# A change to a kernel

A Trainium2 kernel in Tile for eight cores. Each change is traced through the code before it is run; then its result is given, and at the end why.

## The inputs

From the reference program:

~~~python
kernel_name = 'mk_metaformer_d1_conv_nhwc512_7bcb44'
~~~

The reference program's inputs, by name, type and shape, before any split over the cores:

~~~text
x: bfloat16 [64, 14, 14, 512]
L0_conv_Wu: bfloat16 [512, 1024]
L0_conv_bu: bfloat16 [1024]
L0_conv_Wv: bfloat16 [512, 1024]
L0_conv_bv: bfloat16 [1024]
L0_conv_Wo: bfloat16 [1024, 512]
L0_conv_bo: bfloat16 [512]
L0_conv_rpe_pos_w: bfloat16 [2, 512]
L0_conv_rpe_pos_b: bfloat16 [512]
L0_conv_rpe_w1: bfloat16 [512, 512]
L0_conv_rpe_b1: bfloat16 [512]
L0_conv_rpe_w2: bfloat16 [512, 512]
L0_conv_rpe_b2: bfloat16 [512]
L0_conv_rpe_w3: bfloat16 [512, 512]
L0_conv_rpe_b3: bfloat16 [512]
L0_conv_rpe_out_w: bfloat16 [512, 1024]
L0_conv_rpe_out_b: bfloat16 [1024]
L0_ffn_fc1_w: bfloat16 [2048, 512]
L0_ffn_fc1_b: bfloat16 [2048]
L0_ffn_fc2_w: bfloat16 [256, 2048]
L0_ffn_fc2_b: bfloat16 [256]
~~~

## The kernel

This version passes the check below.

~~~python
from contextlib import ExitStack
import numpy as np
import ml_dtypes
import concourse.tile as tile
from concourse import bass, mybir
from concourse.kernels.custom_comms.mesh import (
    tile_mesh_allgather_device,
    tile_mesh_alltoall_device,
)
from concourse.libnrt import (
    PhysicalAddress,
    get_dma_mask_from_physical,
    logical_to_physical_core_id,
)
BF = mybir.dt.bfloat16
F32 = mybir.dt.float32
AF = mybir.ActivationFunctionType
OP = mybir.AluOpType
GROUPS = [list(range(8))]
ALL = ("core_a", "core_b", "hbm")
NPOS = 92
TOK = 1568
NT = 7
NP = 112
NS = 5
def rank_on_chip(arm, r):
    return logical_to_physical_core_id(
        arm.logical - arm.logical % 8 + r, arm.node_id_4, trn_type="TRN2"
    )
def input_shard_spec():
    return {
        "x": (ALL, None, None, None),
        "L0_ffn_fc1_w": (ALL, None),
        "L0_ffn_fc2_w": (None, ALL),
    }
def _consts():
    ident = np.eye(128, dtype=np.float32)
    sel = np.zeros((128, 128), np.float32)
    sel[:64, :64] = np.eye(64)
    sel[64:, 64:] = np.eye(64)
    half = 0.5 * ident
    neg = -0.5 * ident
    n, m = 256, 512
    pos = np.linspace(0.0, 1.0, m, dtype=np.float32) * np.float32(n - 1)
    i0 = np.clip(np.floor(pos).astype(np.int32), 0, n - 2)
    w = pos - i0.astype(np.float32)
    interp = np.zeros((m, n), np.float32)
    interp[np.arange(m), i0] += 1.0 - w
    interp[np.arange(m), i0 + 1] += w
    interp = interp.reshape(4, 128, 256).transpose(1, 0, 2).reshape(128, 1024)
    mats = np.concatenate([ident, sel, half, neg, interp], axis=1)
    q = np.minimum(np.arange(8 * NPOS), 27 * 27 - 1)
    yy, xx = 13 - q // 27, 13 - q % 27
    post = np.stack([yy, xx, np.ones_like(yy)]).astype(np.float32)
    gam = (0.999 ** (np.abs(yy) + np.abs(xx))).astype(np.float32)
    return (
        mats.astype(ml_dtypes.bfloat16),
        post.astype(ml_dtypes.bfloat16),
        gam.reshape(8 * NPOS, 1),
    )
def kernel(tc: tile.TileContext, ins: dict, outs: list) -> None:
    nc = tc.nc
    out = outs[0]
    ins = {k: v[tuple(slice(None) for _ in v.shape)] for k, v in ins.items()}
    out = out[:, :, :, :]
    mats, post, gam = _consts()
    mats_d = nc.inline_tensor(mats, name="c_mats")
    post_d = nc.inline_tensor(post, name="c_post")
    gam_d = nc.inline_tensor(gam, name="c_gam")
    A_d = nc.dram_tensor("a_all", (8 * NPOS, 128), BF)
    W_d = nc.dram_tensor("w_all", (8, 128, 1024), BF)
    with (
        tc.tile_pool(name="cst", bufs=1) as cst,
        tc.tile_pool(name="reg", bufs=1) as reg,
        tc.tile_pool(name="wk", bufs=2) as wk,
        ExitStack() as psum,
        tc.manual_schedule(engines={mybir.EngineType.PE}),
    ):
        pp = psum.enter_context(tc.tile_pool(name="ps", bufs=3, space=bass.MemoryType.PSUM))
        pp1 = psum.enter_context(tc.tile_pool(name="ps1", bufs=2, space=bass.MemoryType.PSUM))
        def bank(name):
            return pp1.tile([128, 512], F32, name=name, tag="bank")
        def bank16(name):
            return pp1.tile([128, 1024], BF, name=name, tag="bank")
        def bank2(name):
            return pp.tile([128, 2, 512], F32, name=name, tag="bank2")
        XNT, WU, WV, U, T, VS, VA = np.cumsum(
            [0, 12544, 8192, 8192, 25088, 75264, 32768]
        ).tolist()
        def at(shape, dt, off, name):
            return reg.tile(shape, dt, name=name, offset=int(off))
        mm = nc.tensor.matmul
        mhalf = cst.tile([128, 2], F32, name="mhalf")
        nc.gpsimd.memset(mhalf[:], -0.5)
        halfs = cst.tile([1, 128], BF, name="halfs")
        nc.vector.memset(halfs[:], 0.5)
        idle = cst.tile([128, 512], BF, name="idle")
        nc.vector.memset(idle[:], 0.0)
        def keep_busy(n):
            pw_ = bank("idle_ps")
            for _ in range(n):
                mm(pw_[:], lhsT=idle[:, 0:128], rhs=idle[:], start=True, stop=True)
        pid = nc.sync.partition_id()
        mat = cst.tile([128, 1536], BF, name="mat")
        ident, sel = mat[:, 0:128], mat[:, 128:256]
        halfI, negI = mat[:, 256:384], mat[:, 384:512]
        interp = mat[:, 512:1536].rearrange("p (k c) -> p k c", k=4)
        x_sb = at([NP, NT, 2, 512], BF, VA, "x_sb")
        xv = ins["x"].flatten().rearrange("(t p e c) -> p t e c", t=NT, p=NP, e=2)
        posT = cst.tile([3, NPOS], BF, name="posT")
        gamt = cst.tile([NPOS, 1], F32, name="gamt")
        pw = at([3, 512], BF, T + 56320, "pw")
        wv = at([128, 4, 1024], BF, WV, "wv")
        wu = at([128, 4, 1024], BF, WU, "wu")
        wvv = ins["L0_conv_Wv"].rearrange("(k p) f -> p k f", p=128)
        junk0 = cst.tile([1, 2], BF, name="junk0")
        nc.scalar.dma_start(out=x_sb[:, 0], in_=xv[:, 0])
        nc.sync.dma_start(out=x_sb[:, 1], in_=xv[:, 1])
        nc.scalar.dma_start(out=mat[:, 0:512], in_=mats_d[:, 0:512])
        nc.scalar.dma_start(out=wv[:, 0:2], in_=wvv[:, 0:2])
        nc.scalar.dma_start(out=wv[:, 2:4], in_=wvv[:, 2:4])
        nc.scalar.activation(junk0[:], mhalf[0:1, :], AF.Silu)
        nc.sync.dma_start(out=posT[:], in_=post_d[:, bass.ds(pid * NPOS, NPOS)])
        nc.sync.dma_start(out=pw[0:2, :], in_=ins["L0_conv_rpe_pos_w"])
        nc.sync.dma_start(
            out=pw[2:3, :], in_=ins["L0_conv_rpe_pos_b"].rearrange("(o f) -> o f", o=1)
        )
        rw, rb = [], []
        for i in (1, 2, 3):
            rw.append(at([128, 4, 512], BF, T + 28672 + 4096 * (i - 1), f"rw{i}"))
            rb.append(at([NPOS, 512], BF, T + 57344 + 1024 * (i - 1), f"rb{i}"))
        row = at([128, 4, 1024], BF, T + 40960, "row")
        rob = at([NPOS, 1024], BF, T + 60416, "rob")
        def load_rw(i):
            nc.sync.dma_start(
                out=rw[i - 1][:],
                in_=ins[f"L0_conv_rpe_w{i}"].rearrange("(k p) f -> p k f", p=128),
            )
        def load_rb(i):
            nc.sync.dma_start(
                out=rb[i - 1][:], in_=ins[f"L0_conv_rpe_b{i}"].partition_broadcast(NPOS)
            )
        bvt = cst.tile([98, 1024], BF, name="bvt")
        load_rw(1)
        nc.sync.dma_start(out=x_sb[:, 2:4], in_=xv[:, 2:4])
        nc.sync.dma_start(out=bvt[:], in_=ins["L0_conv_bv"].partition_broadcast(98))
        load_rb(1)
        load_rw(2)
        load_rb(2)
        load_rw(3)
        load_rb(3)
        nc.sync.dma_start(out=x_sb[:, 4:7], in_=xv[:, 4:7])
        nc.sync.dma_start(
            out=row[:],
            in_=ins["L0_conv_rpe_out_w"].rearrange("(k p) f -> p k f", p=128),
        )
        nc.sync.dma_start(out=rob[:], in_=ins["L0_conv_rpe_out_b"].partition_broadcast(NPOS))
        nc.sync.dma_start(out=gamt[:], in_=gam_d[bass.ds(pid * NPOS, NPOS), :])
        f1 = at([128, 2, 512], BF, VA + 28672, "f1")
        nc.sync.dma_start(
            out=f1[:], in_=ins["L0_ffn_fc1_w"].rearrange("(b p) c -> p b c", p=128)
        )
        f2 = at([128, 2, 256], BF, VA + 30720, "f2")
        nc.sync.dma_start(
            out=f2[:], in_=ins["L0_ffn_fc2_w"].rearrange("(b p) h -> p b h", p=128)
        )
        nc.sync.dma_start(out=mat[:, 512:1536], in_=mats_d[:, 512:1536])
        nc.sync.dma_start(
            out=wu[:], in_=ins["L0_conv_Wu"].rearrange("(k p) f -> p k f", p=128)
        )
        brow = cst.tile([24, 128], BF, name="brow")
        nc.sync.dma_start(
            out=brow[0:8, :], in_=ins["L0_conv_bu"].rearrange("(m p) -> m p", p=128)
        )
        nc.sync.dma_start(
            out=brow[8:24, :], in_=ins["L0_ffn_fc1_b"].rearrange("(m p) -> m p", p=128)
        )
        b2 = cst.tile([1, 256], BF, name="b2")
        nc.sync.dma_start(
            out=b2[:], in_=ins["L0_ffn_fc2_b"].rearrange("(o f) -> o f", o=1)
        )
        def ln_stats(src, eps):
            stat = wk.tile([NP, 2, 6], F32, name="stat")
            mv = wk.tile([NP, 2, 4], F32, name="mv")
            for e in range(2):
                nc.vector.bn_stats(stat[:, e, :], src[:, e, :])
            for e in range(2):
                nc.vector.bn_aggr(mv[:, e, 0:2], stat[:, e, :])
            nc.vector.tensor_scalar(mv[:, :, 2], mv[:, :, 1], eps, None, OP.add)
            nc.gpsimd.tensor_tensor(mv[:, :, 2], mv[:, :, 2], mhalf[0:NP, :], OP.pow)
            return mv
        def ln_shift(mv):
            nc.vector.scalar_tensor_tensor(
                mv[:, :, 3], mv[:, :, 0], -1.0, mv[:, :, 2], OP.mult, OP.mult
            )
        xn = at([NP, NT, 2, 512], BF, VA + 14336, "xn")
        xnT = at([128, 4, TOK], BF, XNT, "xnT")
        mvs = {}
        def norm_stats(t):
            mvs[t] = ln_stats(x_sb[:, t], 1e-6)
        def norm_tile(t):
            mv = mvs[t]
            ln_shift(mv)
            nc.vector.tensor_scalar(
                xn[:, t, 0, :], x_sb[:, t, 0, :], mv[:, 0, 2:3], mv[:, 0, 3:4], OP.mult, OP.add
            )
            nc.scalar.activation(
                xn[:, t, 1, :], x_sb[:, t, 1, :], AF.Identity, bias=mv[:, 1, 3:4], scale=mv[:, 1, 2:3]
            )
        def norm_flip(t):
            tp = bank16("xtp")
            tpv = tp[:, 0:896].rearrange("p (k e n) -> p k e n", k=4, e=2)
            for e in range(2):
                for k in range(4):
                    nc.tensor.transpose(
                        tpv[:, k, e, :], xn[:, t, e, k * 128 : (k + 1) * 128], ident[0:NP, 0:NP]
                    )
            dst = xnT[:, :, t * 224 : (t + 1) * 224].rearrange("p k (n e) -> p k e n", e=2)
            nc.scalar.copy(dst, tpv)
        a_src = at([NPOS, 8, 128], BF, T + 62464, "a_src")
        def rpe_steps():
            r = bank("r0")
            mm(r[0:NPOS, :], lhsT=posT[:], rhs=pw[:], start=True, stop=True)
            yield
            rs = None
            for i in range(4):
                if rs is None:
                    rr = r[0:NPOS, :]
                else:
                    rrt = at([NPOS, 512], F32, T + 64512 + 2048 * (i % 2), "rr")
                    rr = rrt[:]
                    nc.vector.scalar_tensor_tensor(
                        rr, r[0:NPOS, :], rs[:], rb[i - 1][:], OP.mult, OP.add
                    )
                hh = at([NPOS, 512], BF, T + 68608 + 1024 * (i % 2), "hh")
                nc.vector.tensor_scalar(hh[:], rr, 0.0, None, OP.max)
                junk = at([NPOS, 512], BF, T + 70656, "junk")
                rs = wk.tile([NPOS, 1], F32, name="rs")
                nc.scalar.activation(
                    junk[:], rr, AF.Square, scale=float(512**-0.5), accum_out=rs[:]
                )
                nc.gpsimd.tensor_scalar(rs[:], rs[:], 1e-6, None, OP.add)
                nc.gpsimd.tensor_tensor(rs[:], rs[:], mhalf[0:NPOS, 0:1], OP.pow)
                yield
                tp = bank16("rtp")
                for k in range(4):
                    nc.tensor.transpose(
                        tp[:, k * NPOS : (k + 1) * NPOS],
                        hh[:, k * 128 : (k + 1) * 128],
                        ident[0:NPOS, 0:NPOS],
                    )
                hT = at([128, 4, NPOS], BF, T + 71680 + 736 * (i % 2), "hT")
                nc.vector.tensor_copy(
                    hT[:], tp[:, 0 : 4 * NPOS].rearrange("p (k n) -> p k n", k=4)
                )
                yield
                if i < 3:
                    r = bank("r")
                    for k in range(4):
                        mm(r[0:NPOS, :], lhsT=hT[:, k, :], rhs=rw[i][:, k, :], start=(k == 0), stop=(k == 3))
                    yield
            rsg = wk.tile([NPOS, 1], F32, name="rsg")
            nc.vector.tensor_tensor(rsg[:], rs[:], gamt[:], OP.mult)
            robg = at([NPOS, 1024], BF, T + 53248, "robg")
            nc.scalar.mul(robg[:], rob[:], gamt[:])
            for n in range(2):
                pa = bank("pa")
                for k in range(4):
                    mm(
                        pa[0:NPOS, :],
                        lhsT=hT[:, k, :],
                        rhs=row[:, k, n * 512 : (n + 1) * 512],
                        start=(k == 0),
                        stop=(k == 3),
                    )
                nc.vector.scalar_tensor_tensor(
                    a_src[:, 4 * n : 4 * n + 4, :].rearrange("p s c -> p (s c)"),
                    pa[0:NPOS, :],
                    rsg[:],
                    robg[:, n * 512 : (n + 1) * 512],
                    OP.mult,
                    OP.add,
                )
            tile_mesh_alltoall_device(
                tc, A_d[:, :], a_src[:], "R p S c -> S (R p) c", replica_groups=GROUPS
            )
            for i in range(7):
                src = bass.AP(
                    tensor=A_d[:, :].tensor,
                    offset=i * 27 * 128,
                    ap=[[128, 14], [27 * 128, 21], [1, 14 * 128]],
                )
                nc.sync.dma_start(
                    out=tt[i * 14 : (i + 1) * 14].rearrange("p (s q) c -> p s (q c)", s=21), in_=src
                )
            yield
        wsrc = cst.tile([128, 1024], BF, name="wsrc")
        biasT = cst.tile([128, 24], F32, name="biasT")
        def fold_ffn():
            fT = cst.tile([128, 4, 256], BF, name="fT")
            fp = bank16("fp")
            fpv = fp[:].rearrange("p (k h) -> p k h", k=4)
            for k in range(4):
                for hb in range(2):
                    nc.tensor.transpose(
                        fpv[:, k, hb * 128 : (hb + 1) * 128], f1[:, hb, k * 128 : (k + 1) * 128], ident
                    )
            nc.scalar.copy(fT[:], fpv)
            fq = bank16("fq")
            for hb in range(2):
                for ob in range(2):
                    nc.tensor.transpose(
                        fq[:, hb * 256 + ob * 128 : hb * 256 + ob * 128 + 128],
                        f2[:, ob, hb * 128 : (hb + 1) * 128],
                        ident,
                    )
            nc.scalar.mul(wsrc[:, 512:1024], fq[:, 0:512], 0.5)
            yield
            fo = bank("fo")
            for blk in range(2):
                for k in range(4):
                    mm(
                        fo[:, blk * 256 : (blk + 1) * 256],
                        lhsT=interp[:, k, blk * 128 : (blk + 1) * 128],
                        rhs=fT[:, k, :],
                        start=(k == 0),
                        stop=(k == 3),
                    )
            nc.scalar.copy(wsrc[:, 0:512], fo[:])
            yield
            biasp = bank("biasp")
            mm(biasp[:, 0:24], lhsT=brow[:], rhs=ident[0:24, 0:24], start=True, stop=True)
            nc.vector.tensor_copy(biasT[:], biasp[:, 0:24])
            yield
        v_src = at([98, 8, 2048], BF, VS, "v_src")
        v_all = at([98, 8, 2048], BF, VA, "v_all")
        vsv = v_src[:].rearrange("p s (j c) -> p s j c", j=16)
        pvs = {}
        def v_half(i):
            b, h, n = i // 4, i // 2 % 2, i % 2
            if n == 0:
                pvs[0] = bank2("pv")
            pv = pvs[0]
            for k in range(4):
                mm(
                    pv[0:98, n, :],
                    lhsT=xnT[:, k, b * 196 + h * 98 : b * 196 + h * 98 + 98],
                    rhs=wv[:, k, n * 512 : (n + 1) * 512],
                    start=(k == 0),
                    stop=(k == 3),
                )
            if n == 0:
                return
            vpre = wk.tile([98, 1024], BF, name="vpre")
            nc.vector.tensor_add(
                vpre[:], pv[0:98].rearrange("p n c -> p (n c)"), bvt[:]
            )
            nc.scalar.activation(
                vsv[:, :, b * 2 + h, :], vpre[:].rearrange("p (s c) -> p s c", s=8), AF.Silu
            )
        u = at([128, NT, 8, 224], BF, U, "u")
        def u_block(m):
            for t0, n in ((0, 4), (4, 3)):
                pu = bank2("pu")
                step = 256 if n == 4 else 288
                puv = pu[:].rearrange("p a b -> p (a b)")[:, 0 : (n - 1) * step + 224]
                puv = bass.AP(
                    tensor=puv.tensor, offset=puv.offset, ap=[puv.ap[0], [step, n], [1, 224]]
                )
                for j in range(2):
                    w = min(2, n - 2 * j)
                    lo = (t0 + 2 * j) * 224
                    for k in range(4):
                        mm(
                            puv[:, 2 * j : 2 * j + w, :],
                            lhsT=wu[:, k, m * 128 : (m + 1) * 128],
                            rhs=xnT[:, k, lo : lo + w * 224],
                            start=(k == 0),
                            stop=(k == 3),
                        )
                nc.scalar.activation(
                    u[:, t0 : t0 + n, m, :], puv, AF.Silu, bias=biasT[:, m : m + 1]
                )
        tt = at([98, 21 * 14, 128], BF, T, "tt")
        rpe = rpe_steps()
        step = lambda: next(rpe, None)
        fold = fold_ffn()
        fstep = lambda: next(fold)
        S, N, F = (
            lambda t: lambda: norm_stats(t),
            lambda t: lambda: norm_tile(t),
            lambda t: lambda: norm_flip(t),
        )
        plan = {
            0: [N(1), step],
            1: [F(1), S(2), step],
            3: [step, N(2)],
            4: [step],
            6: [F(2), step, S(3)],
            7: [step],
            8: [step],
            9: [N(3)],
            10: [F(3), step, S(4)],
            11: [step],
            12: [step, N(4)],
            14: [step, S(5)],
            15: [F(4), N(5)],
            17: [F(5), S(6)],
            19: [N(6)],
            21: [F(6)],
            24: [fstep],
            27: [fstep],
            29: [fstep],
        }
        with tc.manual_schedule(engines={mybir.EngineType.PE}):
            norm_stats(0)
            keep_busy(12)
            step()
            norm_stats(1)
            norm_tile(0)
            keep_busy(4)
            norm_flip(0)
            step()
            step()
            keep_busy(2)
            for i in range(32):
                for f in plan.get(i, ()):
                    f()
                v_half(i)
            while step():
                pass
        tile_mesh_alltoall_device(tc, v_all[:], v_src[:], replica_groups=GROUPS)
        tile_mesh_allgather_device(
            tc, W_d[:, :, :], wsrc[:], "R p f -> S R p f", replica_groups=GROUPS
        )
        psum.close()
        pp = psum.enter_context(tc.tile_pool(name="ps_b", bufs=4, space=bass.MemoryType.PSUM))
        for m in range(4):
            u_block(m)
        xr = [at([NP, 4, 2, 512], BF, WV, "xr0"), at([NP, 3, 2, 512], BF, VS + 25088, "xr1")]
        nc.sync.dma_start(out=xr[1][:], in_=xv[:, 4:7])
        nc.sync.dma_start(out=xr[0][:], in_=xv[:, 0:4])
        bot = cst.tile([NP, 512], BF, name="bot")
        nc.sync.dma_start(out=bot[:], in_=ins["L0_conv_bo"].partition_broadcast(NP))
        yc = at([128, 196, 64], BF, VS, "yc")
        vav = v_all[:].rearrange("p r (b j) -> p (r b) j", b=8)
        for g in range(16):
            pc = bank2("pc")
            pcv = pc[:, :, 0:392].rearrange("p a (c q) -> p a c q", c=2)
            for cc in range(4):
                c = 4 * g + cc
                for h in range(2):
                    for hi in range(2):
                        mm(
                            pcv[hi * 64 : (hi + 1) * 64, cc // 2, cc % 2, :],
                            lhsT=vav[:, :, h * 128 + c + 64 * hi],
                            rhs=tt[:, 98 * h : 98 * h + 196, c + 64 * hi],
                            start=(h == 0),
                            stop=(h == 1),
                        )
            dst = yc[:, :, 4 * g : 4 * g + 4].rearrange("p q (a c) -> p a c q", a=2)
            if g % 2 == 0:
                nc.vector.tensor_copy(dst, pcv)
            else:
                nc.scalar.copy(dst, pcv)
        wo = at([128, 8, 512], BF, T + 61440, "wo")
        nc.sync.dma_start(
            out=wo[:], in_=ins["L0_conv_Wo"].rearrange("(k p) f -> p k f", p=128)
        )
        wg = at([128, 8, 1024], BF, T + 45056, "wg")
        nc.sync.dma_start(out=wg[:], in_=W_d[:, :, :].rearrange("r p f -> p r f"))
        xb = at([NP, NT, 2, 512], BF, T + 26624, "xb")
        for t in range(NT):
            for e in range(2):
                nc.gpsimd.tensor_add(xb[:, t, e, :], xr[t // 4][:, t % 4, e, :], bot[:])
        yt = at([128, 64, 196], BF, T, "yt")
        for g in range(14):
            py = bank2("py")
            for a in range(2):
                pyv = py[:, a, 0:448].rearrange("p (q b) -> p q b", q=7)
                for q in range(7):
                    for hi in range(2):
                        mm(
                            pyv[hi * 64 : (hi + 1) * 64, q, :],
                            lhsT=yc[:, 195 - g * 14 - a * 7 - q, :],
                            rhs=sel[:, hi * 64 : (hi + 1) * 64],
                            start=True,
                            stop=True,
                        )
            dst = yt[:, :, g * 14 : (g + 1) * 14].rearrange("p b (a q) -> p a q b", a=2)
            src = py[:, :, 0:448].rearrange("p a (q b) -> p a q b", q=7)
            if g % 7 in (1, 3, 5):
                nc.vector.tensor_copy(dst, src)
            else:
                nc.scalar.copy(dst, src)
        y_all = at([128, 8, TOK], BF, VA, "y_all")
        tile_mesh_alltoall_device(
            tc, y_all[:], yt[:].rearrange("p (s b) q -> p s (b q)", s=8), replica_groups=GROUPS
        )
        for m in range(4, 8):
            u_block(m)
        llT = at([128, 2, 784], BF, T + 69632, "llT")
        outv = out.flatten().rearrange("(r t p f) -> t p r f", r=8, t=NT, p=NP)
        wfs, pos, tns, hTs, mvs = {}, {}, {}, {}, {}
        psum.close()
        pool_po = psum.enter_context(tc.tile_pool(name="ps_po", bufs=2, space=bass.MemoryType.PSUM))
        pool_ph = psum.enter_context(tc.tile_pool(name="ps_ph", bufs=2, space=bass.MemoryType.PSUM))
        pool_pl = psum.enter_context(tc.tile_pool(name="ps_pl", bufs=1, space=bass.MemoryType.PSUM))
        pool_pd = psum.enter_context(tc.tile_pool(name="ps_pd", bufs=1, space=bass.MemoryType.PSUM))
        def gate(t, k0=0, k1=8):
            tl = u[:, t, k0:k1]
            nc.vector.tensor_mul(tl, tl, y_all[:, k0:k1, t * 224 : (t + 1) * 224])
        def wo_half(t, e):
            zt = u[:, t].rearrange("p k (n e) -> p k e n", e=2)
            if e == 0:
                pos[t] = pool_po.tile([128, 2, 512], F32, name="po")
            po = pos[t]
            for k in range(8):
                mm(po[0:NP, e, :], lhsT=zt[:, k, e, :], rhs=wo[:, k, :], start=(k == 0), stop=(k == 7))
            if e == 0:
                return
            wf = at([NP, 2, 512], F32, T + 4096 * (t % 5), "wf")
            nc.vector.tensor_add(wf[:], po[0:NP], xb[:, t])
            mvs[t] = ln_stats(wf, 1e-5)
            wfs[t] = wf
        def norm2(t):
            wf, mv = wfs[t], mvs[t]
            tn = at([NP, 2, 512], BF, T + 20480 + 2048 * (t % 3), "tn")
            ln_shift(mv)
            for h in range(2):
                nc.vector.tensor_scalar(
                    tn[:, h, :], wf[:, h, :], mv[:, h, 2:3], mv[:, h, 3:4], OP.mult, OP.add
                )
            nc.gpsimd.tensor_add(wf[:], wf[:], tn[:])
            tns[t] = tn
        def ll_tile(t):
            tn = tns[t]
            pl = pool_pl.tile([128, 512], F32, name="pl")
            plv = pl[:, 0:224].rearrange("p (b n) -> p b n", b=2)
            for blk in range(2):
                for j in range(4):
                    e, par = j // 2, j % 2
                    lo = blk * 256 + par
                    mm(
                        plv[:, blk, :],
                        lhsT=tn[:, e, lo : lo + 255 : 2],
                        rhs=halfI[0:NP, 0:NP],
                        start=(j == 0),
                        stop=(j == 3),
                    )
            nc.scalar.copy(llT[:, :, t * NP : (t + 1) * NP], plv)
        def fc1(t, m4):
            ts = slice(t * NP, (t + 1) * NP)
            if m4 == 0:
                hTs[t] = at([128, 16, NP], BF, VS + 3584 * (t % 4), "hT2")
            hT2 = hTs[t]
            ph = pool_ph.tile([128, 512], F32, name="ph")
            for m in range(4 * m4, 4 * m4 + 4):
                rr, hb = m // 2, m % 2
                for blk in range(2):
                    lo = blk * 256 + hb * 128
                    mm(
                        ph[:, (m % 4) * NP : (m % 4 + 1) * NP],
                        lhsT=wg[:, rr, lo : lo + 128],
                        rhs=llT[:, blk, ts],
                        start=(blk == 0),
                        stop=(blk == 1),
                    )
            for m in range(4 * m4, 4 * m4 + 4):
                nc.scalar.activation(
                    hT2[:, m, :],
                    ph[:, (m % 4) * NP : (m % 4 + 1) * NP],
                    AF.Gelu,
                    bias=biasT[:, 8 + m : 9 + m],
                )
        def fc2(t):
            ts = slice(t * NP, (t + 1) * NP)
            pd = pool_pd.tile([128, 512], F32, name="pd")
            for m in range(16):
                rr, hb = m // 2, m % 2
                lo = 512 + hb * 256
                mm(pd[0:NP, 0:256], lhsT=hTs[t][:, m, :], rhs=wg[:, rr, lo : lo + 256], start=(m == 0), stop=False)
            mm(pd[0:NP, 0:256], lhsT=halfs[:, 0:NP], rhs=b2[:], start=False, stop=False)
            for blk in range(2):
                mm(
                    pd[0:NP, blk * 128 : (blk + 1) * 128],
                    lhsT=llT[:, blk, ts],
                    rhs=negI,
                    start=False,
                    stop=(blk == 1),
                )
            ot = at([NP, 2, 256, 2], BF, T + 40960 + 2048 * (t % 2), "ot")
            flat = ot[:].rearrange("p e c two -> p (e c two)")
            for e in range(2):
                nc.vector.tensor_tensor(
                    ot[:, e],
                    wfs[t][:, e, :].rearrange("p (c two) -> p c two", two=2),
                    pd[0:NP, 0:256].unsqueeze(2).to_broadcast([NP, 256, 2]),
                    OP.add,
                )
                if t == NT - 1:
                    send_out(t, flat, e * 512, e * 512 + 512, cc.sems[t % NS + e])
            if t < NT - 1:
                send_out(t, flat, 0, 1024, cc.sems[t % NS])
        slots = []
        for off in (XNT, XNT + 14336, VS + 14336, VS + 28672, VS + 43008):
            slots.append(at([NP, 7, 1024], BF, off, "slot")[:])
        def send_out(t, mine, lo, hi, sem):
            for arm in tc.SwitchCoreId([mybir.EngineType.Pool, mybir.EngineType.SP], n=128):
                phys = [rank_on_chip(arm, r) for r in range(8)]
                rank = arm.logical % 8
                masks = [get_dma_mask_from_physical(p, phys[0]) for p in phys]
                if rank:
                    to = PhysicalAddress.from_phys(phys[0])
                    dst = slots[t % NS][:, rank - 1]
                    cc.remote_dma(
                        dst[:, lo:hi],
                        mine[:, lo:hi],
                        remote_sem=sem,
                        pid=to.pnc,
                        routing_id=to.rid,
                        dma_engine_mask=masks[rank],
                    )
                else:
                    nc.sync.dma_start(out=outv[t][:, 0, lo:hi], in_=mine[:, lo:hi])
                    if t % NS == 0:
                        cc.wait_entry_barrier(synchronizes=cc.shared_outs)
                    cc.wait_inc(
                        sem,
                        sum(bin(m).count("1") for m in masks[1:]),
                        acquire=[slots[t % NS][:, :, lo:hi]],
                    )
                    nc.sync.dma_start(out=outv[t][:, 1:8, lo:hi], in_=slots[t % NS][:, :, lo:hi])
        def gather(stream, n, sems):
            return tc.collective(
                replica_groups=GROUPS, shared_outs=slots[0:n], sems=sems, stream=stream
            )
        with tc.manual_schedule(engines={mybir.EngineType.PE, mybir.EngineType.DVE}):
            with gather("a", NS, NS) as cc:
                gate(0, 0, 4)
                gate(0, 4, 8)
                for t in range(1, 5):
                    gate(t)
                wo_half(0, 0)
                wo_half(0, 1)
                gate(5)
                norm2(0)
                wo_half(1, 0)
                wo_half(1, 1)
                gate(6)
                wo_half(2, 0)
                ll_tile(0)
                norm2(1)
                for t in range(5):
                    fc1(t, 0)
                    wo_half(t + 2, 1)
                    fc1(t, 1)
                    if t + 3 < NT:
                        wo_half(t + 3, 0)
                    fc1(t, 2)
                    ll_tile(t + 1)
                    norm2(t + 2)
                    if t:
                        fc2(t - 1)
                    fc1(t, 3)
                fc1(5, 0)
                fc1(5, 1)
                fc2(4)
            with gather("b", 2, 3) as cc:
                fc1(5, 2)
                ll_tile(6)
                fc1(5, 3)
                fc1(6, 0)
                fc1(6, 1)
                fc2(5)
                fc1(6, 2)
                fc1(6, 3)
                fc2(6)
~~~

## The check

Each version is built for the chip and then run in the instruction-level simulator with its race detector on. The run must end, and the outputs must be finite and agree with the reference within bounds. A version can fail by a data race, a semaphore race, a deadlock, NaN or inf, wrong values, a read of memory that it has not written, or a refusal by the build. The simulator fills memory that was never written with NaN and refuses most reads of bytes that still belong to an earlier tile. Tile gives a tile its slot at its first write; tiles of one tag take their slots in the order in which the code first writes them, while other ready work may be reordered; a deadlock over slots is found when the kernel is built. The race detector takes semaphore waits and drains, with what follows from them, as order. Queue order serves between TensorE's matmuls and transposes, except in the row-tile case below; on another engine it does not order a compute instruction's write after an earlier compute instruction's read, whatever the distance. It also counts as data races, when nothing orders them, two engines on one PSUM bank and 32-partition quadrant, reads included; two matmuls from different row tiles of one tiling mode into one bank and quadrant; and two Pool instructions in which different Q7 cores both read or both write the same 16 partitions, the cores being counted from each operand's start partition. A wait on an engine's compute instruction covers its earlier compute instructions. Most reads of SBUF or PSUM bytes last written under another tensor's name are refused, padding included.

## Change 1, to the kernel above

~~~diff
--- before.py
+++ after.py
@@ -114,8 +114,8 @@
         wu = at([128, 4, 1024], BF, WU, "wu")
         wvv = ins["L0_conv_Wv"].rearrange("(k p) f -> p k f", p=128)
         junk0 = cst.tile([1, 2], BF, name="junk0")
-        nc.scalar.dma_start(out=x_sb[:, 0], in_=xv[:, 0])
-        nc.sync.dma_start(out=x_sb[:, 1], in_=xv[:, 1])
+        nc.sync.dma_start(out=x_sb[:, 0], in_=xv[:, 0])
+        nc.scalar.dma_start(out=x_sb[:, 1], in_=xv[:, 1])
         nc.scalar.dma_start(out=mat[:, 0:512], in_=mats_d[:, 0:512])
         nc.scalar.dma_start(out=wv[:, 0:2], in_=wvv[:, 0:2])
         nc.scalar.dma_start(out=wv[:, 2:4], in_=wvv[:, 2:4])
@@ -201,12 +201,20 @@
         def norm_tile(t):
             mv = mvs[t]
             ln_shift(mv)
-            nc.vector.tensor_scalar(
-                xn[:, t, 0, :], x_sb[:, t, 0, :], mv[:, 0, 2:3], mv[:, 0, 3:4], OP.mult, OP.add
-            )
-            nc.scalar.activation(
-                xn[:, t, 1, :], x_sb[:, t, 1, :], AF.Identity, bias=mv[:, 1, 3:4], scale=mv[:, 1, 2:3]
-            )
+            for e in range(2):
+                args = xn[:, t, e, :], x_sb[:, t, e, :]
+                if t < 2:
+                    nc.vector.tensor_scalar(
+                        *args, mv[:, e, 2:3], mv[:, e, 3:4], OP.mult, OP.add
+                    )
+                elif e == 0:
+                    nc.scalar.activation(
+                        *args, AF.Identity, bias=mv[:, e, 3:4], scale=mv[:, e, 2:3]
+                    )
+                else:
+                    nc.gpsimd.tensor_scalar(
+                        *args, mv[:, e, 2:3], mv[:, e, 3:4], OP.mult, OP.add
+                    )
         def norm_flip(t):
             tp = bank16("xtp")
             tpv = tp[:, 0:896].rearrange("p (k e n) -> p k e n", k=4, e=2)
@@ -216,7 +224,11 @@
                         tpv[:, k, e, :], xn[:, t, e, k * 128 : (k + 1) * 128], ident[0:NP, 0:NP]
                     )
             dst = xnT[:, :, t * 224 : (t + 1) * 224].rearrange("p k (n e) -> p k e n", e=2)
-            nc.scalar.copy(dst, tpv)
+            if t:
+                nc.scalar.copy(dst, tpv)
+            else:
+                nc.scalar.copy(dst[:, :, :, 0:56], tpv[:, :, :, 0:56])
+                nc.vector.tensor_copy(dst[:, :, :, 56:112], tpv[:, :, :, 56:112])
         a_src = at([NPOS, 8, 128], BF, T + 62464, "a_src")
         def rpe_steps():
             r = bank("r0")
@@ -392,49 +404,44 @@
             lambda t: lambda: norm_flip(t),
         )
         plan = {
-            0: [N(1), step],
-            1: [F(1), S(2), step],
-            3: [step, N(2)],
-            4: [step],
+            1: [step, step, N(1), S(2)],
+            2: [F(1)],
+            3: [step],
+            4: [step, step, N(2)],
             6: [F(2), step, S(3)],
-            7: [step],
-            8: [step],
-            9: [N(3)],
-            10: [F(3), step, S(4)],
+            7: [step, step],
+            8: [N(3)],
+            9: [step, S(4)],
+            10: [F(3), step, N(4)],
             11: [step],
-            12: [step, N(4)],
-            14: [step, S(5)],
-            15: [F(4), N(5)],
-            17: [F(5), S(6)],
-            19: [N(6)],
-            21: [F(6)],
+            12: [S(5)],
+            14: [F(4), N(5)],
+            16: [F(5), S(6)],
+            18: [N(6)],
+            20: [F(6)],
             24: [fstep],
             27: [fstep],
             29: [fstep],
         }
-        with tc.manual_schedule(engines={mybir.EngineType.PE}):
+        with tc.manual_schedule(engines={mybir.EngineType.DVE}):
             norm_stats(0)
             keep_busy(12)
             step()
             norm_stats(1)
             norm_tile(0)
-            keep_busy(4)
             norm_flip(0)
             step()
-            step()
-            keep_busy(2)
-            for i in range(32):
-                for f in plan.get(i, ()):
-                    f()
-                v_half(i)
-            while step():
-                pass
+        step()
+        for i in range(32):
+            for f in plan.get(i, ()):
+                f()
+            v_half(i)
+        while step():
+            pass
         tile_mesh_alltoall_device(tc, v_all[:], v_src[:], replica_groups=GROUPS)
         tile_mesh_allgather_device(
             tc, W_d[:, :, :], wsrc[:], "R p f -> S R p f", replica_groups=GROUPS
         )
-        psum.close()
-        pp = psum.enter_context(tc.tile_pool(name="ps_b", bufs=4, space=bass.MemoryType.PSUM))
         for m in range(4):
             u_block(m)
         xr = [at([NP, 4, 2, 512], BF, WV, "xr0"), at([NP, 3, 2, 512], BF, VS + 25088, "xr1")]
@@ -501,7 +508,7 @@
             u_block(m)
         llT = at([128, 2, 784], BF, T + 69632, "llT")
         outv = out.flatten().rearrange("(r t p f) -> t p r f", r=8, t=NT, p=NP)
-        wfs, pos, tns, hTs, mvs = {}, {}, {}, {}, {}
+        wfs, pos, sms, hTs, mvs = {}, {}, {}, {}, {}
         psum.close()
         pool_po = psum.enter_context(tc.tile_pool(name="ps_po", bufs=2, space=bass.MemoryType.PSUM))
         pool_ph = psum.enter_context(tc.tile_pool(name="ps_ph", bufs=2, space=bass.MemoryType.PSUM))
@@ -519,7 +526,7 @@
                 mm(po[0:NP, e, :], lhsT=zt[:, k, e, :], rhs=wo[:, k, :], start=(k == 0), stop=(k == 7))
             if e == 0:
                 return
-            wf = at([NP, 2, 512], F32, T + 4096 * (t % 5), "wf")
+            wf = at([NP, 2, 512], F32, T + 4096 * (t % 4), "wf")
             nc.vector.tensor_add(wf[:], po[0:NP], xb[:, t])
             mvs[t] = ln_stats(wf, 1e-5)
             wfs[t] = wf
@@ -532,22 +539,21 @@
                     tn[:, h, :], wf[:, h, :], mv[:, h, 2:3], mv[:, h, 3:4], OP.mult, OP.add
                 )
             nc.gpsimd.tensor_add(wf[:], wf[:], tn[:])
-            tns[t] = tn
+            rows = at([NP, 256, 2], F32, T + 72768, "rows")
+            nc.vector.tensor_add(rows[:].rearrange("p c two -> p (c two)"), tn[:, 0], tn[:, 1])
+            sms[t] = at([NP, 256], BF, T + 16384 + 512 * (t % 2), "blocksum")
+            nc.vector.tensor_add(sms[t][:], rows[:, :, 0], rows[:, :, 1])
         def ll_tile(t):
-            tn = tns[t]
             pl = pool_pl.tile([128, 512], F32, name="pl")
             plv = pl[:, 0:224].rearrange("p (b n) -> p b n", b=2)
             for blk in range(2):
-                for j in range(4):
-                    e, par = j // 2, j % 2
-                    lo = blk * 256 + par
-                    mm(
-                        plv[:, blk, :],
-                        lhsT=tn[:, e, lo : lo + 255 : 2],
-                        rhs=halfI[0:NP, 0:NP],
-                        start=(j == 0),
-                        stop=(j == 3),
-                    )
+                mm(
+                    plv[:, blk, :],
+                    lhsT=sms[t][:, blk * 128 : (blk + 1) * 128],
+                    rhs=halfI[0:NP, 0:NP],
+                    start=True,
+                    stop=True,
+                )
             nc.scalar.copy(llT[:, :, t * NP : (t + 1) * NP], plv)
         def fc1(t, m4):
             ts = slice(t * NP, (t + 1) * NP)
@@ -635,7 +641,9 @@
             return tc.collective(
                 replica_groups=GROUPS, shared_outs=slots[0:n], sems=sems, stream=stream
             )
-        with tc.manual_schedule(engines={mybir.EngineType.PE, mybir.EngineType.DVE}):
+        with tc.manual_schedule(
+            engines={mybir.EngineType.PE, mybir.EngineType.DVE, mybir.EngineType.Pool}
+        ):
             with gather("a", NS, NS) as cc:
                 gate(0, 0, 4)
                 gate(0, 4, 8)
~~~

### Trace

1. The hunks in order.
- Load hunk: the queues of `x_sb[:, 0]` and `x_sb[:, 1]` are swapped.
- `norm_tile`: both halves go to VectorE for t < 2; from t = 2 half 0 goes to ScalarE and half 1 to Pool.
- `norm_flip`: for t = 0 the copy out of `xtp` is split between ScalarE and VectorE at n = 56.
- `plan`: steps, S, N and F move; the inner manual scope becomes DVE and ends before the loop; two `keep_busy` calls go.
- The first `psum.close()` and pool `ps_b` (4 slots) go; `bank2` stays on `ps` (3 slots).
- `wf` rotates over 4 slots instead of 5; new tiles `rows` (T+72768) and `blocksum` (T+16384); `tns` becomes `sms`.
- `ll_tile` does one matmul per block instead of four.
- The last manual scope adds Pool.

2. Load swap. Each DMA writes its own slice of `x_sb`, and `norm_stats(t)` reads `x_sb[:, t]`. Tile draws the dependency from the access, so either queue serves. No other tile names these bytes early.

3. `norm_tile`. Is Pool's `tensor_scalar` legal? The input is `x_sb` and the output `xn`, both SBUF; the scalars `mv[:, e, 2:3]` and `mv[:, e, 3:4]` are fp32 [112,1] SBUF operands sharing a dtype. No PSUM operand appears. All operands start at partition 0, so each Q7 core stays on its own 16 partitions. `mv[..., 3]` comes from VectorE in `ln_shift` and `mv[..., 2]` from Pool's pow; both are tracked writes before the read. The formula x·rstd + shift is the same on all three engines.

4. `norm_flip(0)`. The transposes fill `tp[:, 0:896]`, 1792 bytes, one bank. ScalarE reads n 0:56 and VectorE reads n 56:112 over all 128 partitions. Is this a bank collision? The Trainium skill's PSUM page says reads by two engines on one bank and quadrant collide even at disjoint columns. Both accesses name the same tile, though, and Tile serialises any same-bank pair of two engines within a tensor, so VectorE follows ScalarE. The destinations interleave without overlap: n 0:56 covers tokens 0..111, the other 112..223. All 224 are written.

5. Plan counts. `rpe_steps` yields r0 once, three times for each of i = 0, 1, 2, twice for i = 3, and once at the end: 1+9+2+1 = 13. The new calls are 3 before the loop, then 2, 1, 2, 1, 2, 1, 1, 1 at i = 1, 3, 4, 6, 7, 9, 10, 11: 14, so the fourteenth exhausts it harmlessly. `tt` is assigned before the first `step()`, and the thirteenth call, at i = 10, reaches its use.

6. Does every F precede the `v_half` that needs it? F(t) supplies tokens 224t..224t+223.
- `v_half(4)` reads 196..293, needing t = 1; F(1) is at 2.
- `v_half(8)` reads 392..489, t = 2; F(2) is at 6.
- `v_half(12)` reads 588..685, t = 3; F(3) is at 10.
- `v_half(18)` reads 882..979, t = 4; F(4) is at 14.
- `v_half(22)` reads 1078..1175, t = 5; F(5) is at 16.
- `v_half(26)` reads 1274..1371, t = 6; F(6) is at 20.
Each S precedes its N and each N its F: N(1) at 1, N(2) at 4, N(3) at 8, N(4) at 10, N(5) at 14, N(6) at 18.

7. Can the two `mv` slots run out? S(2) comes after N(1) within i = 1, the slot it takes being that of mv 0, already used by N(0). S(3) at 6 follows N(2), S(4) at 9 follows N(3), S(5) at 12 follows N(4), S(6) at 16 follows N(5). At most two are live.

8. Tag `bank`, two slots. A held tile is r, written in one step and read in the next. Between steps 4 and 5 (i = 1) nothing else takes a bank. Steps 7 and 8 (i = 4) do c1 then a2. Step 10 (c2) is followed by step 11 (a3), both at i = 7. Between r0 and its readers stands one `xtp`, which uses the other slot and is drained by its own copies. No tile waits on a later first write of its own tag, so no slot cycle forms. `fold_ffn` is untouched, and all `step` calls with banks are over by i = 11.

9. Removed close. `ps` holds 3×2 banks and `ps1` holds 2, total 8. `pu`, `pc` and `py` each take a `bank2`, fill it and drain it, so three slots suffice. The later `psum.close()` frees both pools, then 2×2 + 2 + 1 + 1 = 8 banks are opened. `bank2` is not called after it.

10. `wf` over four slots. `wo_half(t+2, 1)` runs in trip t, and `fc2(t-1)` later in the same trip. Trip 2 writes wf 4 into slot 0; wf 0's last reader is `fc2(0)` in trip 1. Trip 4 writes wf 6 into slot 2; `fc2(2)` was in trip 3. Trip 1 writes wf 3 in slot 3, fresh. In trip 3 live tiles are 2, 3, 4, 5: four distinct slots. The slots end at T+16384.

11. New addresses. `blocksum` takes 512 bytes at T+16384 or T+16896, ending at T+17408, below `tn` at T+20480. `yt` (T..T+25088) lay there, but its reader is the earlier alltoall, as for `wf`. `rows` is 256·2·4 = 2048 bytes, T+72768..T+74816; `llT` ends at T+69632+3136 = T+72768, and region T ends at T+75264. Only `tt` and old rpe tiles overlapped it, and their readers lie earlier.

12. `blocksum` reuse. `norm2(0)` writes slot 0 and `ll_tile(0)` reads it; `norm2(1)` writes slot 1. Trip 0: `ll_tile(1)`, then `norm2(2)` into slot 0, after `ll_tile(0)`. Trip 4: `ll_tile(5)`, then `norm2(6)` into slot 0, last read by `ll_tile(4)` in trip 3. `ll_tile(6)` comes in stream b. `rows` is written and read on VectorE only; both the read after write and the next trip's overwrite are tracked accesses that Tile synchronises.

13. Arithmetic. Formerly each block summed e = 0, 1 and both parities of channels blk·256 + 2i, times 0.5. Now `rows` adds the two e, then `blocksum` adds the pair, so entry blk·128 + i is the same sum. The fp32 sum is rounded to bf16 once, and `llT` is bf16 anyway, so the shift is about one bf16 rounding. The output is a plain two-input add, not an accumulation. The matmul is [112,128] against [112,112], giving [128,112]; start=True in block 1 clears bits only, and block 0 is finished.

14. Pool in program order. Can rank 0 block itself? Trip t holds Pool's pow for t+2, the `wf` add of `norm2(t+2)`, then `send_out(t-1)`. Rank 0's `wait_inc` needs the other ranks' tile t-1, which they send after their own earlier work without needing rank 0's later work. Readiness of the slots depends on `xnT`, `xr`, `yc` and similar readers, all earlier; stream b's slots 0 and 1 are emptied by the SP DMAs of tiles 0 and 1, from trips 1 and 2. Program order is consistent with all these edges. The insertion of ready signals inside `tc.collective` is not printed.

15. Weighing. No fault was found. The riskiest new access is VectorE's read of `xtp` beside ScalarE's, closed by both copies naming the one tile `tp`, which Tile serialises by bank. Pool's fixed order around the collectives is the remaining uncertainty. The forecast is a pass.

Verdict before the run: it passes the check (chance of passing: 77 in 100).

### Result

The version deadlocked.

~~~text
concourse.bass_interp.DeadlockException: Deadlock detected!
Tile slot_1604 (needed by I-1609, InstRemoteDMABroadcastHostgenTriggerAnt from kernel.py::647) is waiting for a slot of tag 'offset=157952 bytes=14336 bufs=1 align_bytes=32' of pool 'reg' (bufs=1); live tiles on the bytes of that tag's free slots: y_all_1499.
Tile slot_1605 (needed by I-1609, InstRemoteDMABroadcastHostgenTriggerAnt from kernel.py::647) is waiting for a slot of tag 'offset=172288 bytes=14336 bufs=1 align_bytes=32' of pool 'reg' (bufs=1); live tiles on the bytes of that tag's free slots: y_all_1499.
If tiles on the same bytes must be live at the same time, give one of them other bytes, for example with offset= or a larger ring window.
Core 0, ins I-1610, InstRegisterAlu from kernel.py::647 deadlocked waiting for instruction I-1609, InstRemoteDMABroadcastHostgenTriggerAnt from kernel.py::647 to start in instruction I-1610
Core 0, ins I-1643, InstTensorTensor from kernel.py::190 deadlocked waiting for instruction I-1610, InstRegisterAlu from kernel.py::647 to start in instruction I-1643
Core 0, ins I-1646, InstTensorScalarPtr from kernel.py::193 deadlocked waiting for instruction I-1643, InstTensorTensor from kernel.py::190 to complete in instruction I-1646
Core 0, ins I-1647, InstTensorScalarPtr from kernel.py::538 deadlocked waiting for instruction I-1646, InstTensorScalarPtr from kernel.py::193 to complete in instruction I-1647
Core 0, ins I-1647, InstTensorScalarPtr from kernel.py::538 deadlocked waiting for instruction I-1643, InstTensorTensor from kernel.py::190 to complete in instruction I-1647
Core 0, ins I-1648, InstTensorScalarPtr from kernel.py::538 deadlocked waiting for instruction I-1646, InstTensorScalarPtr from kernel.py::193 to complete in instruction I-1648
Core 0, ins I-1648, InstTensorScalarPtr from kernel.py::538 deadlocked waiting for instruction I-1643, InstTensorTensor from kernel.py::190 to complete in instruction I-1648
[cut]
~~~

## Trying a fix

I-1609, from line 647, `with gather("a", NS, NS) as cc:`, cannot start: slot_1604 and slot_1605 (bytes 157952 and 172288, 14336 each) overlap y_all_1499, which sits at VA = 162048 for 25088 bytes. `gate(6)` is the last reader of `y_all`. With VectorE manual, `gate(6)` follows `norm2(0)`, whose line 538 waits for line 193 in `ln_shift`, which waits for the pow of line 190, I-1643, on Pool. The added `mybir.EngineType.Pool` fixes I-1643 behind I-1610, and that behind I-1609, closing the ring. The tail is cut; the link through `gate(6)` follows from the code. The pow must be free to precede the collective's entry. Moving the gates would also open the ring, but removing Pool from this scope also frees the entry of stream "b".

~~~diff
--- before.py
+++ after.py
@@ -643,5 +643,5 @@
             )
         with tc.manual_schedule(
-            engines={mybir.EngineType.PE, mybir.EngineType.DVE, mybir.EngineType.Pool}
+            engines={mybir.EngineType.PE, mybir.EngineType.DVE}
         ):
             with gather("a", NS, NS) as cc:
~~~

Pool may run the pow of `norm2(0)` while the entry waits, so VectorE reaches `gate(6)` and releases `y_all`. The kernel before the change ran its collectives with these same two manual engines. The patch adds no bytes, slots or semaphores. What remains is a fault hidden until now in the four `wf` slots, `rows` or `blocksum`: their spans fit and their reuse follows VectorE order. A pass is likely. Chance of passing: 87 in 100.

The patched version passed the check.

The run confirms that, with Pool out of this manual scope, the build ends and the check passes; nothing was run on a chip. The patch cures the fault for the check and gives up Pool's program order there. "also frees the entry of stream "b"" was never tested. "their reuse follows VectorE order" is not exact: Pool also reads `wf` and TensorE reads `blocksum`. `gate(5)` already stands before `norm2(0)`; placing `gate(6)` there too is another change, and it was not tested.

## Why change 1 failed

The deciding rule comes from the message: a tile placed by offset waits for its slot while a live tile holds any of its bytes. A manual scope also keeps the instructions of each engine that it names in the order in which they are written. The kernel before the change had the same windows and the same gates inside the block, but it did not hold Pool to program order, so Pool's work could go ahead of the waiting collective.

On a chip. The build stops while the instructions are being ordered, so no program exists and nothing reaches a chip.

On a chip. The build stops while the instructions are being ordered, so no program exists and nothing reaches a chip.

The trace in hindsight. The forecast was wrong at step 14. It stated "Readiness of the slots depends on `xnT`, `xr`, `yc` and similar readers, all earlier", without adding up the slot windows against the tiles under them. Two of the windows run into `y_all`, and its readers `gate(0, 0, 4)` to `gate(6)` stand inside the `with gather("a", NS, NS)` block, not before it.

The same step's "Program order is consistent with all these edges" is false, and it was written although the step noted that the insertion of the ready signals is not printed. The printed lines sufficed to suspect the cycle: `shared_outs=slots[0:n]` takes all five windows in stream "a", and `nc.gpsimd.tensor_tensor` with `OP.pow` stands on Pool after the collective opens, while `gate(6)` stands on VectorE, also in program order, behind `norm2(0)`, which reads the result of that pow.

The `wf` and `blocksum` rotations of steps 10 and 12 hold against the code.

To carry over. When Pool is put into a manual scope around a collective, add up the bytes of each `shared_outs` tile, list the tiles still live on them, and check that no reader or writer of those tiles is a Pool instruction written after the collective opens, or waits on one, through data or through another engine's fixed order.
